# A change to a kernel

A Trainium2 kernel in Tile. Each change is traced through the code before it is run; then its result is given, and at the end why.

## The inputs

From the reference program:

~~~python
kernel_name = 'mk_xattn_ffn_d1_seqx_r2_e051e2'
~~~

The reference program's inputs, by name, type and shape:

~~~text
x: float32 [8, 224, 1024]
ctx_2048: float32 [8, 750, 1024]
itok_BxS_0_1023: int32 [8, 224]
L0_xattn_W_kvc: float32 [1024, 256]
L0_xattn_W_dq: float32 [1024, 384]
L0_xattn_W_uq: float32 [384, 2048]
L0_xattn_W_qr: float32 [384, 1024]
L0_xattn_W_uk: float32 [256, 2048]
L0_xattn_W_kr: float32 [256, 64]
L0_xattn_W_uv: float32 [256, 2048]
L0_xattn_W_o: float32 [2048, 1024]
L0_ffn_weight: float32 [1024, 1024]
L0_ffn_bias: float32 [1024]
~~~

## The kernel

This version passes the check below. Lines that stand in the diff are not repeated here, as marked.

~~~python
from contextlib import ExitStack
import numpy as np
import concourse.bass as bass
import concourse.tile as tile
from concourse import mybir
from concourse.masks import make_identity
from concourse._compat import with_exitstack
FP = mybir.dt.float32
FR = mybir.dt.float32r
I32 = mybir.dt.int32
U32 = mybir.dt.uint32
AF = mybir.ActivationFunctionType
ALU = mybir.AluOpType
AX = mybir.AxisListType
PSUM = bass.MemoryType.PSUM
B, LQ, LK, D = 8, 224, 750, 1024
H, HD, KVC, QC, R = 16, 128, 256, 384, 64
NTOK = B * LQ
KT, NKT = 125, 6
NCK = D // 128
KW = KVC + 2 * R
LOOK = 8
WIN = LOOK + 1
GQ = 14
SLOTS = GQ * WIN
NS = SLOTS + 1
GB = LQ // GQ
SG = 8
NST = NTOK // (GQ * SG)
TROWS = LK + 2 * 8 + 1
MEANROW = LK + 2 * LOOK
SMAX = LK - 1 + LOOK
BLK = 2 * LQ
# ... lines 34 to 41 stand in the diff
SCALE = float(np.float32(1.0) / np.sqrt(HD + R).astype(np.float32))
@with_exitstack
def tile_window_mla_binary_ffn(
    ctx: ExitStack,
    tc: tile.TileContext,
    x: bass.AP,
# ... lines 48 to 54 stand in the diff
    w_dq: bass.AP,
    w_uq: bass.AP,
    w_qr: bass.AP,
    w_ukT: bass.AP,
    w_uv: bass.AP,
    w_o: bass.AP,
    w_f: bass.AP,
# ... lines 62 to 68 stand in the diff
):
# ... lines 70 to 78 stand in the diff
        nc.tensor.matmul(out=ps, lhsT=al, rhs=bh, start=False, stop=stop)
    def pool(stack, name, bufs=1, **kw):
        return stack.enter_context(tc.tile_pool(name=name, bufs=bufs, reuse_waits="tile", **kw))
# ... lines 82 to 92 stand in the diff
    make_identity(nc, ident)
    ones = const.tile([128, 128], FP, name="ones")
    nc.vector.memset(ones, 1.0)
# ... lines 96 to 101 stand in the diff
    wap = pool(rest, "wa", side="right")
    stgp = pool(rest, "stg", bufs=5, side="right")
    def weights():
# ... lines 105 to 116 stand in the diff
            nc.vector.bn_stats(stats[:rows, s, :], xt[:, bass.ts(s, 512)])
        mv = p.tile([128, 2], FP, name="mv")
        nc.vector.bn_aggr(mv[:rows], stats[:rows].rearrange("p a b -> p (a b)"))
        rstd = p.tile([128, 1], FP, name="rstd")
        nc.scalar.activation(rstd[:rows], mv[:rows, 1:2], AF.Sqrt, bias=epst[:rows])
        nc.vector.reciprocal(rstd[:rows], rstd[:rows])
# ... lines 123 to 144 stand in the diff
                    split(xnT[0][:, rows, cols], xnT[1][:, rows, cols], tp)
                yield
        with ExitStack() as p0:
            kc = pool(p0, "kc")
            ks = pool(p0, "ks", bufs=2)
            kps = pool(p0, "kps", bufs=3, space=PSUM)
# ... lines 151 to 173 stand in the diff
                for t in (kvt[b], kct[b]):
# ... lines 175 to 180 stand in the diff
                segs = kc.tile([NS, NTOK // GQ], I32, name="segs")
                nc.sync.dma_start(out=segs, in_=seg_slot)
                segf = kc.tile([NS, NTOK // GQ], FP, name="segf")
# ... lines 184 to 213 stand in the diff
                kvs = ks.tile([KT, NKT, KW], FP, name="kvs")
                for t in range(NKT):
                    raw = cast(stage())[:, : NCK * KT]
                    nc.sync.dma_start(out=raw, in_=ctxT[b * NKT + t])
                    ch = ks.tile([128, NCK * KT], FR, name="ch")
                    cl = ks.tile([128, NCK * KT], FR, name="cl")
                    split(ch, cl, raw)
                    ps = kps.tile([KT, KVC + R], FP, name="kvp")
                    for k in range(NCK):
                        c = bass.ts(k, KT)
# ... lines 224 to 230 stand in the diff
                t2 = ks.tile([KT, NKT, R], FP, name="t2", bufs=1)
                nc.gpsimd.tensor_tensor(t1, kr, ropek[:, 0], ALU.mult)
                nc.gpsimd.tensor_tensor(t2[:, :, 0:32], kr[:, :, 32:64], ropek[:, 1, :, 0:32], ALU.mult)
                nc.gpsimd.tensor_tensor(t2[:, :, 32:64], kr[:, :, 0:32], ropek[:, 1, :, 32:64], ALU.mult)
                for e in range(2):
                    nc.gpsimd.tensor_tensor(kvs[:, :, bass.ds(KVC + e * R, R)], t1, t2, ALU.add)
# ... lines 237 to 250 stand in the diff
                pass
        with ExitStack() as p1:
            qw = pool(p1, "qw")
            qs = pool(p1, "qs", bufs=2)
            qps = pool(p1, "qps", bufs=6, space=PSUM)
            qrw = [qw.tile([128, 3 * H * R], FR, name=f"qrw{i}") for i in range(2)]
            ropeq = qw.tile([128, 2, LQ], FP, name="ropeq")
            nc.sync.dma_start(out=ropeq, in_=c_ropeq)
            qr_job = load_weights(qrw, w_qr, 3 * H * R)
            def project(w, width, m, qc):
                ps = qps.tile([128, BLK], FP, name="ps")
                for k in range(3):
# ... lines 263 to 268 stand in the diff
                    ps = qps.tile([128, BLK], FP, name="ps")
                    for k in range(NCK):
# ... lines 271 to 282 stand in the diff
                        if nxt is None:
                            nxt = norm_block(n + 1)
                            xnT = next(nxt)
                        next(nxt, None)
                    if n == NB - 1 and m % 4 == 2:
                        next(uk_job, None)
# ... lines 289 to 332 stand in the diff
            n, off = b * LQ // BLK, b * LQ % BLK
            src = qr_d[n].rearrange("(h r) a i t -> r h a i t", r=32)
            for i in range(2):
                for a in range(2):
                    nc.sync.dma_start(
                        out=cast(qr[bass.ds(i * 64 + a * 32, 32)]), in_=src[:, :, a, i, bass.ds(off, LQ)]
                    )
            qrs[b] = qr
        def window(gg):
            win = awin.tile([NS, KW], FP, name="win")
            nc.gpsimd.indirect_dma_start(
                win, None, kvt[gg // GB], bass.IndirectOffsetOnAxis(ap=idx[:, gg : gg + 1], axis=0)
            )
            tp = aps.tile([128, 512], FP, name="b", tag="b")[:, : 3 * NS].rearrange("p (c s) -> p c s", c=3)
            for c in range(3):
                nc.tensor.transpose(tp[:, c, :], win[:, bass.ts(c, 128)], ident[:NS, :NS])
            wt = [awt.tile([128, 3, NS], FR, name=f"wt{i}") for i in range(2)]
# ... lines 350 to 372 stand in the diff
                pr[:, 0:SLOTS].rearrange("p (q j) -> p q j", j=WIN), ex,
                sm.unsqueeze(2).to_broadcast([128, GQ, WIN]), ALU.mult,
            )
            yield
            pp = apt.tile([128, 128], FP, name="pp", tag="sm")
            nc.tensor.transpose(pp[:NS], pr, ident)
            pts = asm.tile([NS, 128], FP, name="pts", bufs=1)
            nc.scalar.activation(pts, pp[:NS], AF.Copy)
            nc.sync.dma_start(out=pt_d[st], in_=pts)
# ... lines 382 to 399 stand in the diff
                    mm3(ps, uk[0][:, cols], uk[1][:, cols], qn[:, 0, :], qn[:, 1, :], True, True)
                    split(qa[0][:, c, h, :nt], qa[1][:, c, h, :nt], ps)
            for st in range(s0, s0 + ns):
                comp = asm.tile([SLOTS, SG, H], FP, name="comp")
                for g in range(SG):
                    gg = st * SG + g
                    b = gg // GB
                    for a in range(gg, min(NG, gg + AHEAD + 1)):
                        if a not in wts:
                            wts[a] = window(a)
                    if gg % GB == 0 and b + 1 < B:
                        load_qr(b + 1)
                    wt = wts.pop(gg)
                    if g % 2 == 0:
                        sp = asp.tile([NS, 2, H, GQ], FP, name="sp")
                    o = sp[:, g % 2]
                    toks = bass.ds(gg * GQ - tok0, GQ)
                    for c in range(2):
                        mm3(o, wt[0][:, c, :], wt[1][:, c, :], qa[0][:, c, :, toks], qa[1][:, c, :, toks], c == 0, False)
# ... lines 419 to 509 stand in the diff
                cols = bass.ds(c * H * HD + h * HD, HD)
# ... lines 511 to 530 stand in the diff
        if k == 0:
            pss[i] = cps.tile([128, 2, 512], FP, name="ps")
        for hf in range(2):
            c = bass.ts(hf, 512)
# ... lines 535 to 559 stand in the diff
    outer.close()
# ... lines 561 to 587 stand in the diff
        fps = pool(pf, "fps", bufs=2, space=PSUM)
        def turn(i):
# ... lines 590 to 596 stand in the diff
                split(xT[0][:, rows], xT[1][:, rows], tp)
            return xT
        yp = fps.tile([128, 2, 512], FP, name="yp", tag="yp")
        for hf in range(2):
            nc.tensor.matmul(out=yp[:, hf], lhsT=ones, rhs=diag[:, 4 * hf : 4 * hf + 4, :], start=True, stop=True)
        nc.scalar.activation(al, yp.rearrange("p a b -> p (a b)"), AF.Copy, scale=2.0 / D)
        xTs = {0: turn(0)}
        for i in range(NTT):
            if i + 2 < NTT:
                xns[i + 2] = norm(i + 2)
# ... lines 607 to 626 stand in the diff
    return (pos.astype(np.float32)[..., None] * inv.astype(np.float32)).astype(np.float64)
def _constants():
    c_slot = np.zeros((NS, 3 + GQ), np.float32)
    p = np.arange(SLOTS)
    c_slot[:SLOTS, 0] = 1.0
    c_slot[:SLOTS, 1] = p % WIN
# ... lines 633 to 645 stand in the diff
        w = np.asarray(w)
        return w.reshape(w.shape[0] // 128, 128, w.shape[1]).transpose(1, 0, 2)
# ... lines 648 to 654 stand in the diff
    a = {
        "x": np.asarray(x).reshape(NTOK, D),
# ... lines 657 to 663 stand in the diff
        "w_dq": chunks(L0_xattn_W_dq).reshape(128, -1),
        "w_uq": chunks(L0_xattn_W_uq).reshape(128, -1),
        "w_qr": chunks(qr).reshape(128, -1),
        "w_ukT": uk.reshape(128, -1),
        "w_uv": chunks(L0_xattn_W_uv).reshape(128, -1),
        "w_o": chunks(L0_xattn_W_o),
        "w_f": np.asarray(L0_ffn_weight).reshape(NCK, 128, D),
        "w_fT": np.asarray(L0_ffn_weight).T.reshape(NCK, 128, D),
        "bias": np.asarray(L0_ffn_bias).reshape(1, D),
    }
    a.update(_constants())
    return {f"in_{k}": np.ascontiguousarray(v) for k, v in a.items()}
def _build(arrays):
    import concourse.bacc as _bacc
    nc = _bacc.Bacc("TRN2", target_bir_lowering=False, num_devices=1)
    args = [
# ... lines 680 to 686 stand in the diff
    from concourse.bass_utils import run_bass_kernel_spmd as _run
    arrays = _arrays(**inputs)
    r = _run(_build(arrays), [arrays], core_ids=[0])
    return r.results[0]["out_0"].reshape(B, LQ, D)
~~~

## The check

Each version is built for the chip and then run in the instruction-level simulator with its race detector on. The run must end, and the outputs must be finite and agree with the reference within bounds. A version can fail by a data race, a semaphore race, a deadlock, NaN or inf, wrong values, a read of memory that it has not written, or a refusal by the build. The simulator fills memory that was never written with NaN and refuses most reads of bytes that still belong to an earlier tile. Tile gives a tile its slot at its first write; tiles of one tag take their slots in the order in which the code first writes them, while other ready work may be reordered; a deadlock over slots is found when the kernel is built. The race detector takes semaphore waits and drains, with what follows from them, as order. Queue order serves between TensorE's matmuls and transposes, except in the row-tile case below; on another engine it does not order a compute instruction's write after an earlier compute instruction's read, whatever the distance. It also counts as data races, when nothing orders them, two engines on one PSUM bank and 32-partition quadrant, reads included; two matmuls from different row tiles of one tiling mode into one bank and quadrant; and two Pool instructions in which different Q7 cores both read or both write the same 16 partitions, the cores being counted from each operand's start partition. A wait on an engine's compute instruction covers its earlier compute instructions. Most reads of SBUF or PSUM bytes last written under another tensor's name are refused, padding included.

## Change 1, to the kernel above

~~~diff
--- before.py
+++ after.py
@@ -34,8 +34,7 @@
 TQ = 112
 QB = 3 * SG * GQ
 NTT = NTOK // 128
-NEGW = SLOTS + GQ
-WOA = 7
+WOA = 2
 NB = NTOK // BLK
 NEG = -1e30
 EPS = 1e-5
@@ -48,7 +47,6 @@
     ctxT: bass.AP,
     seg_slot: bass.AP,
     seg_all: bass.AP,
-    seg_row: bass.AP,
     w_kvc: bass.AP,
     w_kvcT: bass.AP,
     w_kr: bass.AP,
@@ -62,7 +60,6 @@
     w_fT: bass.AP,
     bias: bass.AP,
     c_slot: bass.AP,
-    c_jj: bass.AP,
     c_ropek: bass.AP,
     c_ropeq: bass.AP,
     out: bass.AP,
@@ -70,9 +67,9 @@
     nc = tc.nc
     def cast(ap):
         return ap.bitcast(FP)
-    def split(hi, lo, src):
+    def split(hi, lo, src, eng=nc.vector):
         nc.scalar.activation(hi, src, AF.Copy)
-        nc.vector.tensor_tensor(lo, src, cast(hi), ALU.subtract)
+        eng.tensor_tensor(lo, src, cast(hi), ALU.subtract)
     def mm3(ps, ah, al, bh, bl, start, stop):
         nc.tensor.matmul(out=ps, lhsT=ah, rhs=bh, start=start, stop=False)
         nc.tensor.matmul(out=ps, lhsT=ah, rhs=bl, start=False, stop=False)
@@ -82,11 +79,14 @@
     dram = ctx.enter_context(tc.tile_pool(name="dram", bufs=1, space=bass.MemoryType.DRAM))
     kvt = [dram.tile([TROWS, KW], FP, name=f"kvt{b}") for b in range(B)]
     kct = [dram.tile([TROWS, KVC], FP, name=f"kct{b}") for b in range(B)]
-    neg_d = dram.tile([NST, 128, NEGW], FP, name="neg_d")
-    qn_d = [dram.tile([H, 128, 2, BLK], FP, name=f"qn{n}") for n in range(NB)]
+    blocks = []
+    for n in (2, 3, 3, 3, 3, 2):
+        blocks.append((sum(m for _, m in blocks), n))
+    qn_d = [dram.tile([H, 128, 2, n * SG * GQ], FP, name=f"qn{s}") for s, n in blocks]
     qr_d = [dram.tile([H * 32, 2, 2, BLK], FP, name=f"qr{n}") for n in range(NB)]
     pt_d = [dram.tile([NS, SG * H], FP, name=f"pt{s}") for s in range(NST)]
-    ot_d = dram.tile([128, H, 2, NTOK], FP, name="ot_d")
+    mexp_d = dram.tile([NS, NTOK], FP, name="mexp_d")
+    ot_d = [dram.tile([128, H, 2, n * SG * GQ], FP, name=f"ot{s}") for s, n in blocks]
     x1_d = [dram.tile([128, D], FP, name=f"x1_{i}") for i in range(NTT)]
     const = pool(ctx, "const")
     ident = const.tile([128, 128], FP, name="ident")
@@ -96,6 +96,7 @@
     cslot = const.tile([NS, 3 + GQ], FP, name="cslot")
     nc.gpsimd.dma_start(out=cslot, in_=c_slot)
     idx = const.tile([NS, NTOK // GQ], U32, name="idx")
+    negs = const.tile([NS, NTOK // GQ], FP, name="negs")
     epst = const.tile([128, 1], FP, name="epst")
     nc.vector.memset(epst, EPS)
     rest = ctx.enter_context(ExitStack())
@@ -105,12 +106,34 @@
         return wap.tile([128, 2, 4096], FR, name="wa", tag="wa")
     def stage():
         return stgp.tile([128, 1024], FR, name="stg", tag="stg")
-    def load_weights(dst, src, n):
+    def load_weights(dst, src, n, lo=nc.vector):
         for c in range(0, n, 1024):
             raw = cast(stage())
             nc.sync.dma_start(out=raw, in_=src[:, bass.ds(c, 1024)])
-            split(dst[0][:, bass.ds(c, 1024)], dst[1][:, bass.ds(c, 1024)], raw)
+            split(dst[0][:, bass.ds(c, 1024)], dst[1][:, bass.ds(c, 1024)], raw, lo)
             yield
+    def pieces(t0, m):
+        for i, (s, n) in enumerate(blocks):
+            lo, hi = max(t0, s * SG * GQ), min(t0 + m, (s + n) * SG * GQ)
+            if lo < hi:
+                yield i, lo, hi
+    def load_qn(i, h):
+        n = blocks[i][1] * SG * GQ
+        qn = stage()[:, 0 : 2 * n].rearrange("p (i t) -> p i t", i=2)
+        nc.sync.dma_start(out=cast(qn), in_=qn_d[i][h])
+        return qn
+    def load_qn0(xp):
+        n, qns = blocks[0][1] * SG * GQ, []
+        for i in range(2):
+            t = xp.tile([128, NCK, BLK], FR, name=f"xnT{i}", tag=f"xnT{i}")
+            t = t.rearrange("p k (i t) -> p k i t", t=n)
+            for k in range(0, NCK, 4):
+                nc.sync.dma_start(
+                    out=cast(t[:, k : k + 4]),
+                    in_=qn_d[0][bass.ds(i * NCK + k, 4)].rearrange("h p i t -> p h i t"),
+                )
+            qns += [t[:, k] for k in range(NCK)]
+        return qns
     def layernorm(p, xt, rows):
         stats = p.tile([128, 2, 6], FP, name="stats")
         for s in range(2):
@@ -123,22 +146,23 @@
         xn = p.tile([rows, D], FP, name="xn")
         nc.vector.tensor_scalar(xn, xt, mv[:rows, 0:1], rstd[:rows], ALU.subtract, ALU.mult)
         return xn
+    px = ctx.enter_context(ExitStack())
+    xp = pool(px, "xp")
     with ExitStack() as p01:
-        xp = pool(p01, "xp")
         uqp = pool(p01, "uqp")
         tpp = pool(p01, "tpp", bufs=2, space=PSUM)
         dqt = weights()
         dq = [dqt[:, i, 0 : NCK * QC] for i in range(2)]
         uq = [uqp.tile([128, 3 * H * HD], FR, name=f"uq{i}") for i in range(2)]
         def norm_block(n):
-            xnT = [xp.tile([128, NCK, BLK], FR, name=f"xnT{i}") for i in range(2)]
+            xnT = [xp.tile([128, NCK, BLK], FR, name=f"xnT{i}", tag=f"xnT{i}") for i in range(2)]
             yield xnT
             for s in range(BLK // TQ):
                 xt = cast(stage())[:TQ]
                 nc.sync.dma_start(out=xt, in_=x[bass.ds(n * BLK + s * TQ, TQ), :])
                 xn = layernorm(xp, xt, TQ)
                 for half in range(2):
-                    tp = tpp.tile([128, 4, TQ], FP, name="tp")
+                    tp = tpp.tile([128, 4, TQ], FP, name="tp", tag="tp")
                     for k in range(4):
                         nc.tensor.transpose(tp[:, k, :], xn[:, bass.ts(half * 4 + k, 128)], ident[:TQ, :TQ])
                     cols, rows = bass.ts(s, TQ), slice(half * 4, half * 4 + 4)
@@ -151,23 +175,23 @@
             wk = [kc.tile([128, NCK, KVC + R], FR, name=f"wk{i}") for i in range(2)]
             wkr = kc.tile([128, 2, R], FP, name="wkr")
             nc.sync.dma_start(out=wkr, in_=w_kr)
-            wraw = [cast(stage()) for _ in range(2)]
             wrawT = [cast(stage()) for _ in range(2)]
             for i in range(2):
+                nc.sync.dma_start(out=wrawT[i], in_=w_kvcT[:, bass.ts(i, 1024)])
+            wraw = [cast(stage()) for _ in range(2)]
+            for i in range(2):
                 nc.sync.dma_start(out=wraw[i], in_=w_kvc[:, bass.ts(i, 1024)])
-            for i in range(2):
-                nc.sync.dma_start(out=wrawT[i], in_=w_kvcT[:, bass.ts(i, 1024)])
             ropek = kc.tile([KT, 2, NKT, R], FP, name="ropek")
             nc.gpsimd.dma_start(out=ropek, in_=c_ropek)
             for i in range(2):
                 k4 = slice(i * 4, i * 4 + 4)
                 split(wk[0][:, k4, 0:KVC], wk[1][:, k4, 0:KVC], wraw[i].rearrange("p (k c) -> p k c", c=KVC))
-            fold = kps.tile([128, NCK, R], FP, name="fold", tag="aux", bufs=1)
-            for k in range(NCK):
-                for c in range(2):
-                    nc.tensor.matmul(out=fold[:, k, :], lhsT=wrawT[c][:, bass.ts(k, 128)], rhs=wkr[:, c, :],
-                                     start=c == 0, stop=c == 1)
-            split(wk[0][:, :, KVC:], wk[1][:, :, KVC:], fold)
+                fold = kps.tile([128, 4, R], FP, name="fold", tag="kvp")
+                for k in range(4):
+                    for c in range(2):
+                        nc.tensor.matmul(out=fold[:, k, :], lhsT=wrawT[c][:, bass.ts(i * 4 + k, 128)],
+                                         rhs=wkr[:, c, :], start=c == 0, stop=c == 1)
+                split(wk[0][:, k4, KVC:], wk[1][:, k4, KVC:], fold)
             zero = kc.tile([LOOK, KW], FP, name="zero")
             nc.vector.memset(zero, 0.0)
             for b in range(B):
@@ -175,6 +199,7 @@
                     w = t.shape[1]
                     nc.gpsimd.dma_start(out=t[0:LOOK, :], in_=zero[:, :w])
                     nc.gpsimd.dma_start(out=t[LOOK + LK : MEANROW, :], in_=zero[:, :w])
+                nc.gpsimd.dma_start(out=kvt[b][MEANROW : MEANROW + 1, KVC:], in_=zero[0:1, KVC:])
             def jobs():
                 yield from load_weights(dq, w_dq, NCK * QC)
                 yield from load_weights(uq, w_uq, 3 * H * HD)
@@ -184,30 +209,39 @@
                 nc.vector.tensor_scalar(segf, segs, 0.0, float(SMAX), ALU.max, ALU.min)
                 nc.vector.tensor_scalar(idx, segf, cslot[:, 0:1], cslot[:, 1:2], ALU.mult, ALU.add)
                 yield
-                jj = kc.tile([128, SLOTS], FP, name="jj")
-                nc.sync.dma_start(out=jj, in_=c_jj)
-                for st in range(NST):
-                    srow = kc.tile([128, GQ], I32, name="srow", bufs=2)
-                    nc.sync.dma_start(out=srow, in_=seg_row[:, st, :])
-                    m = kc.tile([128, NEGW], FP, name="m", bufs=2)
-                    sf = kc.tile([128, GQ], FP, name="sf")
-                    ge = kc.tile([128, GQ], FP, name="ge")
-                    nc.vector.tensor_scalar(ge, srow, 0.0, None, ALU.is_ge)
-                    nc.vector.tensor_scalar(sf, srow, float(SMAX), None, ALU.is_le)
-                    nc.vector.tensor_tensor(m[:, SLOTS:], ge, sf, ALU.mult)
-                    nc.vector.tensor_scalar(sf, srow, 0.0, float(SMAX), ALU.max, ALU.min)
-                    kk = kc.tile([128, GQ, WIN], FP, name="kk")
-                    nc.vector.tensor_tensor(
-                        kk, jj.rearrange("p (q j) -> p q j", j=WIN), sf.unsqueeze(2).to_broadcast([128, GQ, WIN]),
-                        ALU.add,
-                    )
-                    kf = kk.rearrange("p q j -> p (q j)")
-                    nc.vector.tensor_scalar(m[:, :SLOTS], kf, float(LOOK), NEG, ALU.is_lt, ALU.mult)
-                    nc.vector.tensor_scalar(kf, kf, float(SMAX), NEG, ALU.is_gt, ALU.mult)
-                    nc.vector.tensor_tensor(m[:, :SLOTS], m[:, :SLOTS], kf, ALU.add)
-                    nc.gpsimd.dma_start(out=neg_d[st], in_=m)
+                nc.vector.tensor_scalar(segf, segf, cslot[:, 1:2], None, ALU.add)
+                low = kc.tile([NS, NTOK // GQ], FP, name="low")
+                nc.vector.tensor_scalar(low, segf, float(LOOK), NEG / SCALE, ALU.is_lt, ALU.mult)
+                nc.vector.tensor_scalar(segf, segf, float(SMAX), NEG / SCALE, ALU.is_gt, ALU.mult)
+                nc.vector.tensor_tensor(negs, low, segf, ALU.add)
+                yield
+                dd = cslot[:, 3 : 3 + GQ].unsqueeze(1).to_broadcast([NS, LQ // GQ, GQ])
+                for b in range(B):
+                    sa = kc.tile([NS, LQ], I32, name="sa")
+                    nc.sync.dma_start(out=sa, in_=seg_all[:, bass.ts(b, LQ)].to_broadcast([NS, LQ]))
+                    tm, m = kc.tile([NS, LQ], FP, name="tm"), kc.tile([NS, LQ], FP, name="m")
+                    nc.vector.tensor_scalar(tm, sa, 0.0, None, ALU.is_lt)
+                    nc.vector.tensor_scalar(m, sa, float(SMAX), None, ALU.is_gt)
+                    nc.vector.tensor_tensor(tm, tm, m, ALU.add)
+                    m3 = m.rearrange("p (g q) -> p g q", q=GQ)
+                    nc.vector.tensor_scalar(m3, dd, -1.0, cslot[:, 2:3], ALU.mult, ALU.add)
+                    nc.vector.tensor_tensor(m, m, tm, ALU.mult)
+                    nc.vector.tensor_tensor(m3, m3, dd, ALU.add)
+                    nc.sync.dma_start(out=mexp_d[:, bass.ts(b, LQ)], in_=m)
                     yield
+            def mean_row(b, kvs):
+                ksum = xp.tile([KT, KVC], FP, name="ksum")
+                nc.vector.tensor_reduce(ksum, kvs[:, :, 0:KVC].rearrange("p t c -> p c t"), AX.X, ALU.add)
+                yield
+                mp = tpp.tile([128, KVC], FP, name="mp", tag="tp")
+                nc.tensor.matmul(out=mp, lhsT=ones[:KT, :], rhs=ksum, start=True, stop=True)
+                mrow = xp.tile([1, KVC], FP, name="mrow")
+                nc.scalar.activation(mrow, mp[0:1, :], AF.Copy, scale=1.0 / LK)
+                nc.gpsimd.dma_start(out=kvt[b][MEANROW : MEANROW + 1, 0:KVC], in_=mrow)
+                nc.gpsimd.dma_start(out=kct[b][MEANROW : MEANROW + 1, :], in_=mrow)
+                yield
             job = jobs()
+            mean = iter(())
             first = norm_block(0)
             xnT = next(first)
             for b in range(B):
@@ -224,7 +258,9 @@
                         mm3(ps, ch[:, c], cl[:, c], wk[0][:, k, :], wk[1][:, k, :], k == 0, k == NCK - 1)
                     nc.scalar.activation(kvs[:, t, 0 : KVC + R], ps, AF.Copy)
                     next(job, None)
-                    if b == B - 1 and t < 4:
+                    if t == 2:
+                        next(mean, None)
+                    if (b, t) in ((B - 2, 1), (B - 2, 4), (B - 1, 1), (B - 1, 3)):
                         next(first)
                 kr = kvs[:, :, KVC : KVC + R]
                 t1 = ks.tile([KT, NKT, R], FP, name="t1", bufs=1)
@@ -237,14 +273,8 @@
                 keys = slice(LOOK, LOOK + LK)
                 nc.gpsimd.dma_start(out=kvt[b][keys, :].rearrange("(t p) c -> p t c", p=KT), in_=kvs)
                 nc.gpsimd.dma_start(out=kct[b][keys, :].rearrange("(t p) c -> p t c", p=KT), in_=kvs[:, :, 0:KVC])
-                ksum = ks.tile([KT, KW], FP, name="ksum", bufs=1)
-                nc.vector.tensor_reduce(ksum, kvs.rearrange("p t c -> p c t"), AX.X, ALU.add)
-                mp = kps.tile([128, KW], FP, name="mp", tag="aux", bufs=1)
-                nc.tensor.matmul(out=mp, lhsT=ones[:KT, :], rhs=ksum, start=True, stop=True)
-                mrow = ks.tile([1, KW], FP, name="mrow", bufs=1)
-                nc.scalar.activation(mrow, mp[0:1, :], AF.Copy, scale=1.0 / LK)
-                nc.gpsimd.dma_start(out=kvt[b][MEANROW : MEANROW + 1, :], in_=mrow)
-                nc.gpsimd.dma_start(out=kct[b][MEANROW : MEANROW + 1, :], in_=mrow[:, 0:KVC])
+                mean = mean_row(b, kvs)
+                next(mean)
             for _ in job:
                 pass
             for _ in first:
@@ -263,6 +293,19 @@
                     c = bass.ds(k * width + m * 128, 128)
                     mm3(ps, w[0][:, c], w[1][:, c], qc[0][:, k, :], qc[1][:, k, :], k == 0, k == 2)
                 return ps
+            def project_rope(n, h4, qc):
+                pa = project(qrw, H * R, 2 * h4, qc)
+                pb = project(qrw, H * R, 2 * h4 + 1, qc)
+                cs, sn = (ropeq[:, i, :].unsqueeze(1).to_broadcast([128, 2, LQ]) for i in range(2))
+                ts = [qs.tile([128, 2, LQ], FP, name=f"t{i}", bufs=1) for i in range(4)]
+                for t, (p, r) in zip(ts, ((pa, cs), (pb, sn), (pa, sn), (pb, cs))):
+                    nc.vector.tensor_tensor(t, p.rearrange("p (b t) -> p b t", b=2), r, ALU.mult)
+                nc.gpsimd.tensor_tensor(ts[0], ts[0], ts[1], ALU.subtract)
+                nc.gpsimd.tensor_tensor(ts[2], ts[2], ts[3], ALU.add)
+                st = qs.tile([128, 2, 2, BLK], FR, name="qst")
+                for ab in range(2):
+                    split(st[:, ab, 0, :], st[:, ab, 1, :], ts[2 * ab].rearrange("p b t -> p (b t)"))
+                nc.sync.dma_start(out=qr_d[n][bass.ts(h4, 128)], in_=cast(st))
             for n in range(NB):
                 qc = [qw.tile([128, 3, BLK], FR, name=f"qc{i}") for i in range(2)]
                 for m in range(3):
@@ -271,12 +314,14 @@
                         c = bass.ds(k * QC + m * 128, 128)
                         mm3(ps, dq[0][:, c], dq[1][:, c], xnT[0][:, k, :], xnT[1][:, k, :], k == 0, k == NCK - 1)
                     split(qc[0][:, m, :], qc[1][:, m, :], ps)
+                    next(mean, None)
                     if n == 0:
                         next(qr_job, None)
                 if n == NB - 1:
                     ukt = weights()
                     uk = [ukt[:, i, :] for i in range(2)]
                     uk_job = load_weights(uk, w_ukT, H * KVC)
+                    qns = load_qn0(xp)
                 nxt = None
                 for m in range(H):
                     if n + 1 < NB and m % 3 == 2:
@@ -289,44 +334,29 @@
                     ps = project(uq, H * HD, m, qc)
                     st = stage()[:, 0 : 2 * BLK].rearrange("p (i t) -> p i t", i=2)
                     split(st[:, 0, :], st[:, 1, :], ps)
-                    nc.sync.dma_start(out=qn_d[n][m], in_=cast(st))
+                    for i, lo, hi in pieces(n * BLK, BLK):
+                        o = blocks[i][0] * SG * GQ
+                        nc.sync.dma_start(
+                            out=qn_d[i][m][:, :, lo - o : hi - o], in_=cast(st[:, :, lo - n * BLK : hi - n * BLK])
+                        )
+                    if m in (3, 6, 9, 12):
+                        project_rope(n, m // 3 - 1, qc)
                 if nxt is not None:
                     for _ in nxt:
                         pass
-                for h4 in range(H // 4):
-                    pa = project(qrw, H * R, 2 * h4, qc)
-                    pb = project(qrw, H * R, 2 * h4 + 1, qc)
-                    cs, sn = (ropeq[:, i, :].unsqueeze(1).to_broadcast([128, 2, LQ]) for i in range(2))
-                    ts = [qs.tile([128, 2, LQ], FP, name=f"t{i}", bufs=1) for i in range(4)]
-                    for t, (p, r) in zip(ts, ((pa, cs), (pb, sn), (pa, sn), (pb, cs))):
-                        nc.vector.tensor_tensor(t, p.rearrange("p (b t) -> p b t", b=2), r, ALU.mult)
-                    nc.gpsimd.tensor_tensor(ts[0], ts[0], ts[1], ALU.subtract)
-                    nc.gpsimd.tensor_tensor(ts[2], ts[2], ts[3], ALU.add)
-                    st = qs.tile([128, 2, 2, BLK], FR, name="qst")
-                    for ab in range(2):
-                        split(st[:, ab, 0, :], st[:, ab, 1, :], ts[2 * ab].rearrange("p b t -> p (b t)"))
-                    nc.sync.dma_start(out=qr_d[n][bass.ts(h4, 128)], in_=cast(st))
     qap = rest.enter_context(tc.tile_pool(name="qa", bufs=1, reuse_waits="tile", side="right"))
     def pair():
         return [qap.tile([128, 2, H, QB], FR, name=f"qa{i}", tag=f"qa{i}") for i in range(2)]
-    def blocks():
-        first = 0
-        for n in (3, 3, 3, 3, 2, 2):
-            yield first, n
-            first += n
-    def tokens(t0, m):
-        while m:
-            k = min(m, BLK - t0 % BLK)
-            yield t0 // BLK, t0 % BLK, k
-            t0, m = t0 + k, m - k
+    pv = ExitStack()
+    awin = pool(pv, "awin", bufs=13)
+    asm = pool(pv, "asm", bufs=2)
+    pvp = ExitStack()
+    apt = pool(pvp, "apt", bufs=1, space=PSUM)
     with ExitStack() as p2:
         aqr = pool(p2, "aqr", bufs=2)
-        awin = pool(p2, "awin", bufs=6)
         awt = pool(p2, "awt", bufs=3)
-        asm = pool(p2, "asm", bufs=2)
         aps = pool(p2, "aps", bufs=5, space=PSUM)
         asp = pool(p2, "asp", bufs=2, space=PSUM)
-        apt = pool(p2, "apt", bufs=1, space=PSUM)
         qrs = {}
         def load_qr(b):
             qr = aqr.tile([128, H, LQ], FR, name="qr")
@@ -350,23 +380,23 @@
             split(wt[0], wt[1], tp)
             return wt
         def softmax(st, comp):
-            neg = asm.tile([128, NEGW], FP, name="neg")
-            nc.sync.dma_start(out=neg, in_=neg_d[st])
+            nc.vector.tensor_tensor(
+                comp, comp, negs[:SLOTS, bass.ts(st, SG)].unsqueeze(2).to_broadcast([SLOTS, SG, H]), ALU.add
+            )
             cp = apt.tile([128, 128], FP, name="cp", tag="sm")
             nc.tensor.transpose(cp[:, :SLOTS], comp.rearrange("p a h -> p (a h)"), ident[:SLOTS, :SLOTS])
+            yield
+            cq = cp[:, :SLOTS].rearrange("p (q j) -> p q j", j=WIN)
+            mx = asm.tile([128, GQ], FP, name="mx", bufs=1)
+            nc.vector.tensor_reduce(mx, cq, AX.X, ALU.max)
             tsc = asm.tile([128, GQ, WIN], FP, name="tsc", bufs=1)
-            flat = tsc.rearrange("p q j -> p (q j)")
-            nc.vector.scalar_tensor_tensor(flat, cp[:, :SLOTS], SCALE, neg[:, :SLOTS], ALU.mult, ALU.add)
-            mx = asm.tile([128, GQ], FP, name="mx", bufs=1)
-            nc.vector.tensor_reduce(mx, tsc, AX.X, ALU.max)
-            nc.vector.tensor_tensor(tsc, tsc, mx.unsqueeze(2).to_broadcast([128, GQ, WIN]), ALU.subtract)
+            nc.vector.tensor_tensor(tsc, cq, mx.unsqueeze(2).to_broadcast([128, GQ, WIN]), ALU.subtract)
             ex = asm.tile([128, GQ, WIN], FP, name="ex", bufs=1)
-            nc.scalar.activation(ex, tsc, AF.Exp)
+            nc.scalar.activation(ex, tsc, AF.Exp, scale=SCALE)
             yield
             sm = asm.tile([128, GQ], FP, name="sm", bufs=1)
             nc.vector.tensor_reduce(sm, ex, AX.X, ALU.add)
             nc.vector.reciprocal(sm, sm)
-            nc.vector.tensor_tensor(sm, sm, neg[:, SLOTS:], ALU.mult)
             pr = asm.tile([128, NS], FP, name="pr", bufs=1)
             nc.gpsimd.memset(pr[:, SLOTS:NS], 1.0)
             nc.vector.tensor_tensor(
@@ -382,18 +412,15 @@
             yield
         NG = NTOK // GQ
         AHEAD = 2
-        load_qr(0)
         wts = {}
         pending = None
-        for s0, ns in blocks():
+        for i, (s0, ns) in enumerate(blocks):
             tok0, nt = s0 * SG * GQ, ns * SG * GQ
             qa = pair()
             for h in range(H):
-                qn = stage()[:, 0 : 2 * nt].rearrange("p (i t) -> p i t", i=2)
-                at = 0
-                for n, off, m in tokens(tok0, nt):
-                    nc.sync.dma_start(out=cast(qn[:, :, at : at + m]), in_=qn_d[n][h][:, :, off : off + m])
-                    at += m
+                qn = qns.pop(0) if qns else load_qn(i, h)
+                if i == 0 and h == 3:
+                    load_qr(0)
                 for c in range(2):
                     ps = aps.tile([128, 512], FP, name="b", tag="b")[:, :nt]
                     cols = bass.ds(h * KVC + c * 128, 128)
@@ -419,91 +446,94 @@
                     rope = qrs[b][:, :, bass.ds(gg % GB * GQ, GQ)]
                     nc.tensor.matmul(out=o, lhsT=wt[0][:, 2, :], rhs=rope, start=False, stop=False)
                     nc.tensor.matmul(out=o, lhsT=wt[1][:, 2, :], rhs=rope, start=False, stop=True)
-                    if pending is not None and g in (2, 4, 6):
+                    if pending is not None and g in (2, 3, 5, 7):
                         next(pending)
                     if g % 2:
                         md = asm.tile([SLOTS, 2 * H, GQ], FP, name="md")
-                        nc.vector.tensor_tensor(
-                            md, sp[:SLOTS].rearrange("p e h q -> p (e h) q"),
-                            cslot[:SLOTS, 3 : 3 + GQ].unsqueeze(1).to_broadcast([SLOTS, 2 * H, GQ]), ALU.mult,
+                        src, eng = sp[:SLOTS].rearrange("p e h q -> p (e h) q"), nc.vector
+                        if g % 4 == 3:
+                            ev = asm.tile([SLOTS, 2 * H, GQ], FP, name="ev", bufs=1)
+                            nc.scalar.activation(ev, src, AF.Copy)
+                            src, eng = ev, nc.gpsimd
+                        eng.tensor_tensor(
+                            md, src, cslot[:SLOTS, 3 : 3 + GQ].unsqueeze(1).to_broadcast([SLOTS, 2 * H, GQ]), ALU.mult
                         )
                         nc.vector.tensor_reduce(
                             comp[:, g - 1 : g + 1, :].rearrange("p a h -> p (a h)"), md, AX.X, ALU.add
                         )
                 pending = softmax(st, comp)
-        for _ in pending:
-            pass
     outer = ctx.enter_context(ExitStack())
     uvt = weights()
     uv = [uvt[:, i, :] for i in range(2)]
-    uv_job = load_weights(uv, w_uv, 2 * H * HD)
-    pv = ExitStack()
+    uv_job = load_weights(uv, w_uv, 2 * H * HD, nc.gpsimd)
     vw = pool(pv, "vw")
-    vwin = pool(pv, "vwin", bufs=20)
-    vpe = pool(pv, "vpe", bufs=4)
-    pvp = ExitStack()
-    vps = pool(pvp, "vps", bufs=4, space=PSUM)
-    vops = pool(pvp, "vops", bufs=3, space=PSUM)
+    vwin = pool(pv, "vwin", bufs=14)
+    vpe = pool(pv, "vpe", bufs=7)
+    vps = pool(pvp, "vps", bufs=5, space=PSUM)
+    vops = pool(pvp, "vops", bufs=2, space=PSUM)
     mexp = vw.tile([NS, NTOK // GQ, GQ], FP, name="mexp")
-    mf = mexp.rearrange("p g q -> p (g q)")
-    for c in range(NTOK // BLK):
-        sa = vw.tile([NS, BLK], I32, name="sa")
-        nc.sync.dma_start(out=sa, in_=seg_all[:, bass.ts(c, BLK)].to_broadcast([NS, BLK]))
-        tm, m = vw.tile([NS, BLK], FP, name="tm"), mf[:, bass.ts(c, BLK)]
-        nc.vector.tensor_scalar(tm, sa, 0.0, None, ALU.is_lt)
-        nc.vector.tensor_scalar(m, sa, float(SMAX), None, ALU.is_gt)
-        nc.vector.tensor_tensor(tm, tm, m, ALU.add)
-        nc.vector.tensor_scalar(tm, tm, cslot[:, 2:3], None, ALU.mult)
-        nc.vector.tensor_tensor(
-            m.rearrange("p (g q) -> p g q", q=GQ), tm.rearrange("p (g q) -> p g q", q=GQ),
-            cslot[:, 3 : 3 + GQ].unsqueeze(1).to_broadcast([NS, BLK // GQ, GQ]), ALU.add,
-        )
+    nc.sync.dma_start(out=mexp.rearrange("p g q -> p (g q)"), in_=mexp_d)
     pts = {}
-    def values(gg):
+    def prepare(gg):
         st, g = gg // SG, gg % SG
         if st not in pts:
             pts[st] = vpe.tile([NS, SG, H], FP, name="pt", bufs=2)
             nc.sync.dma_start(out=pts[st].rearrange("p g h -> p (g h)"), in_=pt_d[st])
-        win = vwin.tile([NS, KVC], FP, name="win")
+        if gg < blocks[0][1] * SG:
+            win = awin.tile([NS, KW], FP, name="win")[:, 0:KVC]
+        else:
+            win = vwin.tile([NS, KVC], FP, name="win")
         nc.gpsimd.indirect_dma_start(
             win, None, kct[gg // GB], bass.IndirectOffsetOnAxis(ap=idx[:, gg : gg + 1], axis=0)
         )
         pe = vpe.tile([NS, H, GQ], FP, name="pe")
-        eng = nc.gpsimd if gg % 3 == 0 else nc.vector
-        eng.tensor_tensor(
+        nc.vector.tensor_tensor(
             pe, pts[st][:, g, :].unsqueeze(2).to_broadcast([NS, H, GQ]),
             mexp[:, gg, :].unsqueeze(1).to_broadcast([NS, H, GQ]), ALU.mult,
         )
+        return win, pe
+    def values(gg):
+        win, pe = pes.pop(gg)
         op = vps.tile([128, 2, H, GQ], FP, name="op")
         for c in range(2):
             nc.tensor.matmul(out=op[:, c], lhsT=win[:, bass.ts(c, 128)], rhs=pe, start=True, stop=True)
         return op
-    blk = list(blocks())
-    EARLY = 2
-    ops = {}
-    for i, (s0, ns) in enumerate(blk):
+    ready, made = 0, 0
+    pes, ops = {}, {}
+    def ahead(gg, limit):
+        nonlocal ready, made
+        while made < min(limit, gg + 1):
+            while ready < min(NTOK // GQ, made + 4):
+                pes[ready] = prepare(ready)
+                ready += 1
+            ops[made] = values(made)
+            made += 1
+    for i, (s0, ns) in enumerate(blocks):
         tok0, nt = s0 * SG * GQ, ns * SG * GQ
         g0, g1 = s0 * SG, (s0 + ns) * SG
         oc = pair()
         for gg in range(g0, g1):
-            op = ops.pop(gg) if gg in ops else values(gg)
+            ahead(gg + 2, g1)
+            if gg in (1, 3, 5, 7):
+                next(pending, None)
+            op = ops.pop(gg)
             toks = bass.ds(gg * GQ - tok0, GQ)
             split(oc[0][:, :, :, toks], oc[1][:, :, :, toks], op)
             if i == 0 and gg % 4 == 1:
                 next(uv_job, None)
-        if i + 1 < len(blk):
-            for gg in range(g1, g1 + EARLY):
-                ops[gg] = values(gg)
-        else:
+        ahead(g1 + 3, NTOK // GQ)
+        if i + 1 == len(blocks):
             pv.close()
             wpa = pool(outer, "wpa")
-            wrp = pool(outer, "wrp", bufs=3)
+            wrp = pool(outer, "wrp", bufs=2)
             wo = {}
             def load_wo(p, k):
                 wo[k] = [p.tile([128, D], FR, name=f"wo{k}_{e}") for e in range(2)]
                 raw = wrp.tile([128, D], FP, name="raw")
                 nc.sync.dma_start(out=raw, in_=w_o[:, k, :])
-                split(wo[k][0], wo[k][1], raw)
+                nc.scalar.activation(wo[k][0], raw, AF.Copy)
+                eng = nc.gpsimd if k % 2 else nc.vector
+                eng.tensor_tensor(wo[k][1], raw, cast(wo[k][0]), ALU.subtract)
         for h in range(H):
             ps = vops.tile([128, QB], FP, name="ops")[:, :nt]
             for c in range(2):
@@ -511,20 +541,32 @@
                 mm3(ps, uv[0][:, cols], uv[1][:, cols], oc[0][:, c, h, :nt], oc[1][:, c, h, :nt], c == 0, c == 1)
             so = stage()[:, 0 : 2 * nt].rearrange("p (i t) -> p i t", i=2)
             split(so[:, 0, :], so[:, 1, :], ps)
-            nc.sync.dma_start(out=ot_d[:, h, :, bass.ds(tok0, nt)], in_=cast(so))
-            if i + 1 == len(blk) and h % 2 == 1 and len(wo) < WOA:
+            nc.sync.dma_start(out=ot_d[i][:, h], in_=cast(so))
+            if i + 1 == len(blocks) and h % 2 == 1 and len(wo) < WOA:
                 load_wo(wpa, len(wo))
     pvp.close()
     rest.close()
     wpb = pool(outer, "wpb")
     pc = ExitStack()
     ox = pool(pc, "ox", bufs=3, side="right")
+    ftp = pool(ctx, "ftp", bufs=2, space=PSUM)
     cps = pool(pc, "cps", bufs=3, space=PSUM)
     ots, xts, pss = {}, {}, {}
     def load_tile(i):
         ots[i] = ox.tile([128, H, 2, 128], FR, name="ot")
-        for e in range(2):
-            nc.sync.dma_start(out=cast(ots[i][:, :, e, :]), in_=ot_d[:, :, e, bass.ts(i, 128)])
+        for k in range(0, H, 8):
+            load_part(i, k, 8)
+        load_x(i)
+    def load_part(i, k, n):
+        if i not in ots:
+            ots[i] = ox.tile([128, H, 2, 128], FR, name="ot")
+        for j, lo, hi in pieces(i * 128, 128):
+            o = blocks[j][0] * SG * GQ
+            nc.sync.dma_start(
+                out=cast(ots[i][:, k : k + n, :, lo - i * 128 : hi - i * 128]).rearrange("p h e t -> p (h e) t"),
+                in_=ot_d[j][:, k : k + n, :, lo - o : hi - o].rearrange("p h e t -> p (h e) t"),
+            )
+    def load_x(i):
         xts[i] = ox.tile([128, D], FP, name="xt")
         nc.sync.dma_start(out=xts[i], in_=x[bass.ts(i, 128), :])
     def contract(i, k):
@@ -535,25 +577,34 @@
             mm3(pss[i][:, hf], ots[i][:, k, 0, :], ots[i][:, k, 1, :], wo[k][0][:, c], wo[k][1][:, c], k == 0, k == H - 1)
     def residual(i):
         nc.vector.tensor_tensor(xts[i], pss[i].rearrange("p a b -> p (a b)"), xts[i], ALU.add)
-        nc.sync.dma_start(out=x1_d[i], in_=xts[i])
-    for i in range(2):
-        load_tile(i)
-    for k in range(WOA, H):
-        load_wo(wpb, k)
-    load_tile(2)
+        nc.gpsimd.dma_start(out=x1_d[i], in_=xts[i])
+    order = [0, 2, 1] + list(range(3, NTT))
+    lead, last = order[:2], order[-3:]
+    for k in range(0, H, 2):
+        for i in lead:
+            load_part(i, k, 2)
+        for k1 in range(len(wo), min(H, k + 3)):
+            load_wo(wpb, k1)
+    for i in lead:
+        load_x(i)
+    load_tile(order[2])
+    asum = const.tile([128, NCK], FP, name="asum")
     for k in range(H):
-        for i in range(2):
+        for i in lead:
             contract(i, k)
-    for i in range(2):
-        residual(i)
-        load_tile(3 + i)
-    for i in range(2, NTT - 3):
-        for k in range(H):
-            contract(i, k)
-        residual(i)
-        if i + 3 < NTT:
-            load_tile(i + 3)
-    last = range(NTT - 3, NTT)
+    for n, i in enumerate(order):
+        if i not in lead and i not in last:
+            for k in range(H):
+                contract(i, k)
+        if i not in last:
+            residual(i)
+            if n + 3 < NTT:
+                load_tile(order[n + 3])
+            if n in (4, 5):
+                for k in range(4 * n - 16, 4 * n - 12):
+                    raw = wrp.tile([128, D], FP, name="raw")
+                    nc.sync.dma_start(out=raw, in_=w_f[k])
+                    nc.vector.tensor_reduce(asum[:, k : k + 1], raw, AX.X, ALU.add, apply_absolute_value=True)
     for k in range(H):
         for i in last:
             contract(i, k)
@@ -561,27 +612,23 @@
     with ExitStack() as pf:
         fw = pool(pf, "fw")
         fx = pool(pf, "fx", bufs=2)
+        x1s = {}
+        def norm(i):
+            x1s[i] = fx.tile([128, D], FP, name="x1", bufs=5)
+            nc.sync.dma_start(out=x1s[i], in_=x1_d[i])
+            return layernorm(fx, x1s[i], 128)
+        xns = {i: norm(i) for i in range(2)}
         sg = [fw.tile([128, D], FR, name=f"sg{k}") for k in range(NCK)]
         al = fw.tile([128, D], FP, name="al")
         bs = fw.tile([128, D], FP, name="bs")
-        nc.sync.dma_start(out=bs, in_=bias.to_broadcast([128, D]))
-        asum = fw.tile([128, NCK], FP, name="asum")
         for k in range(NCK):
             wr = fx.tile([128, D], FP, name="wr", bufs=3)
             nc.sync.dma_start(out=wr, in_=w_fT[k])
             nc.vector.tensor_scalar(sg[k], wr, 0.0, 0.5, ALU.is_ge, ALU.subtract)
-            wr = fx.tile([128, D], FP, name="wr", bufs=3)
-            nc.sync.dma_start(out=wr, in_=w_f[k])
-            nc.vector.tensor_reduce(asum[:, k : k + 1], wr, AX.X, ALU.add, apply_absolute_value=True)
+        nc.sync.dma_start(out=bs, in_=bias.to_broadcast([128, D]))
         diag = fw.tile([128, NCK, 128], FP, name="diag")
         for k in range(NCK):
             nc.vector.tensor_scalar(diag[:, k], ident, asum[:, k : k + 1], None, ALU.mult)
-        x1s = {}
-        def norm(i):
-            x1s[i] = fx.tile([128, D], FP, name="x1", bufs=3)
-            nc.sync.dma_start(out=x1s[i], in_=x1_d[i])
-            return layernorm(fx, x1s[i], 128)
-        xns = {i: norm(i) for i in range(2)}
         for i in last:
             residual(i)
         pc.close()
@@ -590,7 +637,7 @@
             xn = xns.pop(i)
             xT = [fx.tile([128, NCK, 128], FR, name=f"xT{e}") for e in range(2)]
             for half in range(2):
-                tp = fps.tile([128, 4, 128], FP, name="tp")
+                tp = ftp.tile([128, 4, 128], FP, name="tp")
                 for k in range(4):
                     nc.tensor.transpose(tp[:, k, :], xn[:, bass.ts(half * 4 + k, 128)], ident)
                 rows = slice(half * 4, half * 4 + 4)
@@ -607,20 +654,22 @@
             if i + 1 < NTT:
                 xTs[i + 1] = turn(i + 1)
             xT = xTs.pop(i)
+            x1 = x1s.pop(i)
+            nc.gpsimd.tensor_tensor(x1, x1, bs, ALU.add)
             yp = fps.tile([128, 2, 512], FP, name="yp", tag="yp")
-            for k in range(NCK):
-                for e in range(2):
-                    for hf in range(2):
+            y = fx.tile([128, D], FP, name="y")
+            for hf in range(2):
+                c = bass.ts(hf, 512)
+                for k in range(NCK):
+                    for e in range(2):
                         nc.tensor.matmul(
-                            out=yp[:, hf], lhsT=xT[e][:, k], rhs=sg[k][:, bass.ts(hf, 512)],
+                            out=yp[:, hf], lhsT=xT[e][:, k], rhs=sg[k][:, c],
                             start=k == 0 and e == 0, stop=k == NCK - 1 and e == 1,
                         )
-            x1 = x1s.pop(i)
-            nc.gpsimd.tensor_tensor(x1, x1, bs, ALU.add)
-            y = fx.tile([128, D], FP, name="y")
-            nc.vector.tensor_tensor(y, yp.rearrange("p a b -> p (a b)"), al, ALU.mult)
-            nc.gpsimd.tensor_tensor(y, y, x1, ALU.add)
-            nc.sync.dma_start(out=out[bass.ts(i, 128), :], in_=y)
+                nc.vector.tensor_tensor(y[:, c], yp[:, hf], al[:, c], ALU.mult)
+                eng = nc.vector if i == NTT - 1 else nc.gpsimd
+                eng.tensor_tensor(y[:, c], y[:, c], x1[:, c], ALU.add)
+                nc.sync.dma_start(out=out[bass.ts(i, 128), c], in_=y[:, c])
 def _rope_angles(pos):
     half = R // 2
     inv = np.float32(1.0) / np.float32(10000.0) ** (np.arange(half, dtype=np.float32) / np.float32(half))
@@ -633,13 +682,12 @@
     c_slot[SLOTS, 1] = MEANROW
     c_slot[SLOTS, 2] = 1.0
     c_slot[p, 3 + p // WIN] = 1.0
-    c_jj = np.broadcast_to((p % WIN).astype(np.float32), (128, SLOTS))
     ang = _rope_angles(np.arange(LK).reshape(NKT, KT).T)
     c, s = np.cos(ang), np.sin(ang)
     c_ropek = np.stack([np.concatenate([c, c], -1), np.concatenate([-s, s], -1)], 1).astype(np.float32)
     ang = np.tile(_rope_angles(np.arange(LQ)).T, (4, 1))
     c_ropeq = np.stack([np.cos(ang), np.sin(ang)], 1).astype(np.float32)
-    return {"c_slot": c_slot, "c_jj": c_jj, "c_ropek": c_ropek, "c_ropeq": c_ropeq}
+    return {"c_slot": c_slot, "c_ropek": c_ropek, "c_ropeq": c_ropeq}
 def _arrays(x, ctx_2048, itok_BxS_0_1023, L0_xattn_W_kvc, L0_xattn_W_dq, L0_xattn_W_uq, L0_xattn_W_qr,
             L0_xattn_W_uk, L0_xattn_W_kr, L0_xattn_W_uv, L0_xattn_W_o, L0_ffn_weight, L0_ffn_bias):
     def chunks(w):
@@ -648,7 +696,6 @@
     seg = np.asarray(itok_BxS_0_1023).reshape(NTOK // GQ, GQ)
     slot = np.zeros((NS, NTOK // GQ), seg.dtype)
     slot[:SLOTS] = np.repeat(seg, WIN, axis=1).T
-    row = np.repeat(seg.reshape(NST, SG, GQ).transpose(1, 0, 2), H, axis=0)
     ctx = np.asarray(ctx_2048).reshape(B * NKT, KT, NCK, 128).transpose(0, 3, 2, 1)
     uk = np.asarray(L0_xattn_W_uk).reshape(KVC, H, HD).transpose(2, 1, 0)
     qr = np.asarray(L0_xattn_W_qr).reshape(QC, 4, 4, 2, 32).transpose(0, 1, 3, 2, 4).reshape(QC, H * R)
@@ -657,7 +704,6 @@
         "ctxT": ctx.reshape(B * NKT, 128, NCK * KT),
         "seg_slot": slot,
         "seg_all": seg.reshape(1, NTOK),
-        "seg_row": row,
         "w_kvc": chunks(L0_xattn_W_kvc).reshape(128, -1),
         "w_kvcT": chunks(np.asarray(L0_xattn_W_kvc).T).reshape(128, -1),
         "w_kr": chunks(L0_xattn_W_kr),
@@ -680,7 +726,7 @@
         nc.dram_tensor(k, v.shape, mybir.dt.from_np(v.dtype), kind="ExternalInput").ap() for k, v in arrays.items()
     ]
     args.append(nc.dram_tensor("out_0", (NTOK, D), FP, kind="ExternalOutput").ap())
-    with tile.TileContext(nc) as tc:
+    with tile.TileContext(nc,schedule_with_timeline_sim=True) as tc:
         tile_window_mla_binary_ffn(tc, *args)
     return nc
 def kernel(**inputs):
~~~

### Trace

1. The diff, in order.
- Constants: `WOA` 7 to 2, `NEGW` dropped. Inputs `seg_row` and `c_jj` go.
- `split` gains `eng`.
- DRAM: `blocks` is a list (2,3,3,3,3,2); `qn_d` and `ot_d` are per block; `mexp_d` is new.
- `negs` joins const; `load_weights` gains `lo`; `pieces`, `load_qn`, `load_qn0` are new.
- `xp` moves from `p01` to `px`, a stack entered on `ctx`.
- `fold` is split over tag "kvp"; tag "aux" goes. Masks are built in slot layout; `mean_row` uses tag "tp".
- `project_rope` is interleaved among the heads, and `qns` is loaded into xnT slots.
- `awin` goes from 6 to 13 slots, and `awin`, `asm`, `apt` outlive `p2`. `softmax` has an extra yield, and `ev` is new.
- Values phase: `prepare`/`ahead`, vwin 14, vpe 7, vps 5, vops 2, wrp 2.
- Output projection: `load_part`, `order`, `ftp` on ctx, `asum` in const.
- FFN: x1 has 5 slots, output goes by halves. The build adds `schedule_with_timeline_sim`.

2. Blocks. Starts are 0,2,5,8,11,14, and the counts sum to 16 = NST (1792/112). `pieces(448,448)` for n=1 meets block 1 (224..560) and block 2 (560..896), giving 448..560 and 560..896. The last, n=3 (1344..1792), gives block 4 to 1568 and block 5 from 1568. Every token of each qn tensor is written once per head. The index arithmetic closes.

3. First query block. `load_qn0` has n = 224 and takes xnT tiles [128,8,448], viewed as k,(2,224): 448 elements per k, a fit. Two tiles hold 16 heads. Does the load precede the writes of qn_d[0]? Those come from n=0 only (tokens 0..447 cover block 0), while the load is traced at n=3, so the DRAM dependency is tracked. Its slot waits for the last reads of n=3's xnT, which are the qc matmuls traced above it. The order closes.

4. PSUM banks. Key phase: tpp 2 + kps 3 = 5. Query: 2 + 6 = 8. Attention: apt 1 + aps 5 + asp 2 = 8. Values: apt 1 + vps 5 + vops 2 = 8; `op` is 2*16*14*4 = 1792 bytes, one bank. Output: ftp 2 + cps 3*2 = 8. FFN: ftp 2 + yp 4 = 6. The `fold` tile is 4*64*4 = 1024 bytes and shares kvp's bank size. PSUM fits throughout.

5. Engines. `prepare` puts the gather on GpSimd from DRAM into SBUF, which is legal. In `md`, the GpSimd branch first evacuates `sp` to `ev` through ScalarE, so no Pool operand is in PSUM. The `lo` subtraction on GpSimd for uv reads `raw` and the hi part, both SBUF; `load_wo` does too. `softmax` reads only `cp` from PSUM as its tensor input. These are legal, by the Trainium skill's PSUM page.

6. Mask values. A wholly invalid token was zeroed by `sm*neg`; now `mexp` carries it. For slot rows m = (-dd+0)*tm+dd, so an invalid token gives 0 and a valid one dd. For the mean row, cslot column 2 is 1 and dd is 0, so m = tm, which is 1 when invalid. That matches the earlier formula. `negs` is NEG/SCALE before scaling; both -1e30 terms stay finite, and Exp of scaled differences agrees. The MEANROW rope columns now come from `zero`, and only slot 126 gathers them, which the softmax ignores. Values close.

7. Suspicion: who frees `xp`? It is opened as `px = ctx.enter_context(ExitStack())`, `xp = pool(px, "xp")`. No printed line closes `px`, so it lives until `ctx` ends. In any case `qns.pop(0) if qns` reads its tiles in the attention phase, while `qap`, `aqr`, `awin` and `awt` are open. The space must be added up.

8. SBUF per partition in the attention phase, in bytes:
- const: ident 512, ones 512, idx 512, negs 512, cslot 68, epst 4, asum 32: about 2.2 KB.
- wa: 2*4096*4 = 32768.
- stg: 5*4096 = 20480.
- xp: two xnT at 8*448*4 = 14336 each, 28672; xn 4096; ksum 1024; mrow 1024; small tiles about 70: 34880.
- qa: 2*16*336*4 = 43008, two tags: 86016.
- aqr: 16*224*4 = 14336, two slots: 28672.
- awin: 384*4*13 = 19968.
- awt: 3*127*4 = 1524, two names by three slots: 9144.
- asm: comp 1024, md 3584, ev 1792, tsc 504, ex 504, pr 508, pts 512, mx and sm 112: 8540.
Total: 2152+32768+20480+34880+86016+28672+19968+9144+8540 = 242620. The Trainium skill's SBUF page gives 224 KiB active and about 208 KiB usable. The sum is over by about 30,000 bytes, and it exceeds even 229376.

9. Can anything in that sum be absent? `rest` (wa, stg, qa) closes only after the values phase. `p01` closes uqp, already left out. `p2` opens aqr and awt beside awin and asm. Without xp the sum is 207740, which fits, so xp is the excess. The old version had xp inside `p01`, 6 awin slots and no ev, and summed under the limit.

10. A second place. After `rest.close()`: wpa holds 2*2*4096 = 16384; wrp 8192; wpb holds the other 14 weights, 14*8192 = 114688; ox is 3*(16384+4096) = 61440; const 2152; xp 34880. Total 237736, again above about 208 KiB. In the old version: wpa 57344, wrp 12288, wpb 73728, ox 61440, plus const, about 206.5 KB, which fits. This confirms the counting method against passing code.

11. Remaining: pipelining of values. At block 0, `ahead(gg+2,16)` prepares up to made+4. `pts` for stage st is read by `prepare` of tile 8*st; the last stage (1) of block 0 ends at group 15. `next(pending)` at gg 1,3,5,7 finishes stage 15, well before its group 120. `pes` holds at most four live pairs, under vpe's 7 slots for `pe`. No deadlock shows here.

12. Forecast. No race or numeric fault emerged; the order of the xnT reuse and the masks hold. The space sum fails on any schedule, because the pools are open together, and pool placement comes at build time. A refusal for lack of SBUF is expected first. The remaining doubt is whether the builder places pools in some way other than as simultaneous reservations.

Verdict before the run: the build refuses it (chance of passing: 12 in 100).

### Result

The version was refused by the build.

~~~text
ValueError: Not enough space for pool "aqr" with 28 kb per partition, max_allocated=0 in MemoryType.SB. There was 7.6875 kb per partition left
  Pool allocated at kernel.py:78
  line 735, in kernel: r = _run(_build(arrays), [arrays], core_ids=[0])
  line 730, in _build: tile_window_mla_binary_ffn(tc, *args)
~~~

## Trying a fix

Steps 7 to 9 found it: with `xp` open, placing `aqr` needs 28 kb, and 7.6875 kb remain. A repair must end `xp` after block 0's last `qns` read but beneath no newer left-side pool. Closing there also cures step 10.

~~~diff
--- before.py
+++ after.py
@@ -349,11 +349,8 @@
         return [qap.tile([128, 2, H, QB], FR, name=f"qa{i}", tag=f"qa{i}") for i in range(2)]
     pv = ExitStack()
-    awin = pool(pv, "awin", bufs=13)
-    asm = pool(pv, "asm", bufs=2)
     pvp = ExitStack()
     apt = pool(pvp, "apt", bufs=1, space=PSUM)
     with ExitStack() as p2:
-        aqr = pool(p2, "aqr", bufs=2)
-        awt = pool(p2, "awt", bufs=3)
+        aqr = pool(p2, "aqr", bufs=2, side="right")
         aps = pool(p2, "aps", bufs=5, space=PSUM)
         asp = pool(p2, "asp", bufs=2, space=PSUM)
@@ -427,4 +424,9 @@
                     mm3(ps, uk[0][:, cols], uk[1][:, cols], qn[:, 0, :], qn[:, 1, :], True, True)
                     split(qa[0][:, c, h, :nt], qa[1][:, c, h, :nt], ps)
+            if i == 0:
+                px.close()
+                awin = pool(pv, "awin", bufs=13)
+                asm = pool(pv, "asm", bufs=2)
+                awt = pool(p2, "awt", bufs=3)
             for st in range(s0, s0 + ns):
                 comp = asm.tile([SLOTS, SG, H], FP, name="comp")
~~~

While block 0 reads `qns`, const, `xp`, the right-side pools and `aqr` take about 205000 bytes. After `px.close()`, `awin`, `asm` and `awt` replace `xp`, about 208000 in all, under about 212,800; the values phase needs about 199000 and the output projection about 203000. Each side closes its newest pool first. The closures first use the moved pools after they open. The main risk is a race or a slot deadlock that the refusal hid. Chance of passing: 74 in 100.

The patched version passed the check.

The run confirms that the moved pools fit and that no hidden race or deadlock shows; the patched version was not run on a chip. The patch cures the fault. The words "A repair must" above are too strong: giving up the `qns` prefetch, with `xp` back inside `p01`, would also free the bytes. The patch keeps the `qns` prefetch, but `awin` and `awt` now open after block 0's head loop, likely on bytes that `xp` held, so the first window gathers may lose overlap with that loop. The tail's space was summed and built, not tested alone.

## Why change 1 failed

The deciding rule is that pools open together on one side or both share one budget per partition. The Trainium skill's SBUF page gives its size, about 208 KiB; that both sides draw on it follows from the message, whose 7.6875 kb is about what remains once the open pools of both sides are added up. A pool's bytes return only when its stack closes. Before the change `xp` stood inside `p01`, so its space came back before `awin`, `asm` and `aqr` were opened.

On a chip. The build refuses this version, so no program exists and nothing reaches a chip.

The trace in hindsight. The forecast was right, and by the real cause. Step 8 decided it, with step 7 supplying the unclosed `px`; `aqr` is the first of that phase's pools not to fit.

One small figure is false. Step 8's "small tiles about 70" is 48+8+4 = 60 before padding, so `xp` is 34876 and the total 242616 before padding, with about 30,000 over; nothing turns on it. Step 5 is also inexact in saying that `softmax` reads only `cp` from PSUM: `nc.scalar.activation(pts, pp[:NS], AF.Copy)` reads `pp` there too. That read is legal on ScalarE, so the step's conclusion stands. The total of step 8 includes `awt`, which was never reached.

Step 10's second overflow is real by the arithmetic: about 237700. Step 11 did not sum the values phase, about 233600 bytes by the same count. The failing build reached neither; in the patched version `px.close()` removes both.

The result settles step 12's doubt: the pools are reserved together.

To carry over. When a change moves a pool to a longer-lived stack, or adds tiles or slots to a pool, find the line that closes the pool's stack, then add up in bytes every pool open together in each later phase against about 208 KiB per partition.
